# A change to a kernel

A Trainium2 kernel in Tile for eight cores. Each change is traced through the code before it is run; then its result is given, and at the end why.

## The inputs

The reference program's inputs, by name, type and shape, before any split over the cores:

~~~text
x: bfloat16 [64, 256, 256]
adj: bfloat16 [64, 256, 256]
L0_gnn_w_se: bfloat16 [3, 256]
L0_gnn_b_se: bfloat16 [3]
L0_gnn_conv1_w: bfloat16 [256, 256, 1]
L0_gnn_bn1_g: bfloat16 [256]
L0_gnn_bn1_b: bfloat16 [256]
L0_gnn_bn1_m: bfloat16 [256]
L0_gnn_bn1_v: bfloat16 [256]
L0_gnn_conv2_w: bfloat16 [256, 256, 17]
L0_gnn_bn2_g: bfloat16 [256]
L0_gnn_bn2_b: bfloat16 [256]
L0_gnn_bn2_m: bfloat16 [256]
L0_gnn_bn2_v: bfloat16 [256]
L0_gnn_w_msg: bfloat16 [256, 256]
L0_gnn_b_msg: bfloat16 [256]
L0_gnn_w_ih: bfloat16 [768, 512]
L0_gnn_b_ih: bfloat16 [768]
L0_gnn_w_hh: bfloat16 [768, 256]
L0_gnn_b_hh: bfloat16 [768]
L1_gnn_W_rel: bfloat16 [256, 256]
L1_gnn_b_rel: bfloat16 [256]
L1_gnn_W_root: bfloat16 [256, 256]
L1_gnn_ln_gamma: bfloat16 [256]
L1_gnn_ln_beta: bfloat16 [256]
~~~

## The kernel

This version passes the check below. Parts that the changes do not touch are left out, as marked.

~~~python
from concourse import mybir, bass
from concourse.libnrt import PhysicalAddress, get_dma_mask_from_physical, logical_to_physical_core_id
from concourse.masks import make_identity
FP = mybir.dt.float32
BF = mybir.dt.bfloat16
I32 = mybir.dt.int32
ACT = mybir.ActivationFunctionType
OP = mybir.AluOpType
NB = 8
G = 4
EPS = 1e-5
INJECT = (4, 6, 7,)
BEFORE = ("aaaaaaassstttstutstttdessbtudtsedeyddtsyyddeyqdwqsuyddvddwdcsyddcdwcdyvyssdcccccwffwyffvswfwwccwcfcg"
          "cffwggggcffgccckwgckgkwhhggkkkhhhkhlwlhihwh")
AFTER = ("kilhllimliilmlimjjinjjinnjjmmojnonjpooopp")
def input_shard_spec():
    ax = ("core_a", "core_b", "hbm")
    return {"x": (ax, None, None), "adj": (ax, None, None)}
def kernel(tc, ins, outs):
    nc = tc.nc
    out = outs[0]
    groups = [list(range(8))]
    from contextlib import ExitStack
    es = ExitStack()
    with es:
        cst = es.enter_context(tc.sbuf_pool(name="cst", bufs=1))
        wk = es.enter_context(tc.sbuf_pool(name="wk", bufs=2))
        ps = es.enter_context(tc.psum_pool(name="ps", bufs=4))
        tmp_es = ExitStack()
        tmp = tmp_es.enter_context(tc.sbuf_pool(name="tmp", bufs=1))
        def mmt(shape, dt=FP):
            return ps.tile(shape, dt, name="mm", tag="mm", bufs=8)
        def cvt(shape):
            return mmt(shape)
        ident = cst.tile([128, 128], BF, name="ident")
        make_identity(nc, ident[:])
        xn = cst.tile([128, NB, 2, 256], BF, name="xn")
        an = tmp.tile([128, NB, 2, 256], BF, name="an")
        def load_nodes(eng, dst, src, b0, b1):
            eng.dma_start(out=dst[:, b0:b1].rearrange("q b t d -> q b (t d)"),
                          in_=src[b0:b1].rearrange("b (q t) d -> q b (t d)", t=2))
        def load_rows(eng, w, nt, cols, name):
            t = tmp.tile([128, nt, cols], BF, name=name)
            eng.dma_start(out=t[:], in_=w.rearrange("(t p) c -> p t c", p=128))
            return t
        prow = [cst.tile([16, 128], BF, name=f"prow{i}") for i in range(3)]
        pre = ["L0_gnn_"] * 10 + ["L1_gnn_"] * 2
        names = ["bn1_g", "bn1_b", "bn1_m", "bn1_v", "bn2_g", "bn2_b", "bn2_m", "bn2_v",
                 "b_ih", "b_hh", "ln_gamma", "ln_beta"]
        def load_params(eng, which, i):
            r = 0
            for n in which:
                src = ins[pre[n] + names[n]]
                k = src.shape[0] // 128
                eng.dma_start(out=prow[i][r:r + k, :], in_=src.rearrange("(k p) -> k p", p=128))
                r += k
        c2n = tmp.tile([128, 2, 256 * 17], BF, name="c2n")
        sen = cst.tile([3, 256], BF, name="sen")
        bse = cst.tile([128, 3], BF, name="bse")
        bmsg = cst.tile([128, 256], BF, name="bmsg")
        brel = cst.tile([128, 256], BF, name="brel")
        nc.vector.memset(brel[:], 0.0)
        E = mybir.EngineType
        with tc.manual_schedule(engines={E.SP, E.Activation}):
            load_nodes(nc.sync, xn, ins["x"], 0, 2)
            load_params(nc.scalar, range(4), 0)
            nc.gpsimd.dma_start(out=bse[:], in_=ins["L0_gnn_b_se"][:].partition_broadcast(128))
            nc.gpsimd.dma_start(out=sen[:], in_=ins["L0_gnn_w_se"][:, :])
            nc.gpsimd.dma_start(out=bmsg[:], in_=ins["L0_gnn_b_msg"][:].partition_broadcast(128))
            load_params(nc.gpsimd, range(4, 8), 2)
            c1n = load_rows(nc.sync, ins["L0_gnn_conv1_w"].rearrange("o i k -> o (i k)"), 2, 256, "c1n")
            load_nodes(nc.sync, xn, ins["x"], 2, 4)
            msn = load_rows(nc.sync, ins["L0_gnn_w_msg"], 2, 256, "msn")
            load_nodes(nc.sync, an, ins["adj"], 0, 4)
            c2src = ins["L0_gnn_conv2_w"].rearrange("(t p) i k -> t p (i k)", p=128)
            nc.sync.dma_start(out=c2n[:, 0, :], in_=c2src[0])
            nc.sync.dma_start(out=c2n[:, 1, :], in_=c2src[1])
            load_nodes(nc.sync, xn, ins["x"], 4, 8)
            load_nodes(nc.sync, an, ins["adj"], 4, 8)
            ihn = load_rows(nc.sync, ins["L0_gnn_w_ih"], 6, 512, "ihn")
            hhn = load_rows(nc.sync, ins["L0_gnn_w_hh"], 6, 256, "hhn")
            reln = load_rows(nc.sync, ins["L1_gnn_W_rel"], 2, 256, "reln")
            rootn = load_rows(nc.sync, ins["L1_gnn_W_root"], 2, 256, "rootn")
            load_params(nc.gpsimd, range(8, 12), 1)
            nc.gpsimd.dma_start(out=brel[0:1, :], in_=ins["L1_gnn_b_rel"].rearrange("(o d) -> o d", o=1))
        ones_c = cst.tile([128, 1], BF, name="ones_c")
        nc.vector.memset(ones_c[:], 1.0)
        def rsqrt(out_, v, n):
            t = wk.tile([128, n], FP, name="nt", tag=f"nt{n}", bufs=2)
            c = 0.703952253
            nc.vector.tensor_scalar(out_.bitcast(I32), v.bitcast(I32), -0.5, 1595932665.0, OP.mult, OP.add)
            for k0, k1 in ((-1.0, 2.38924456), (-0.5 * c ** 3, 1.5 * c)):
                nc.vector.tensor_mul(t[:], out_, out_)
                nc.vector.scalar_tensor_tensor(t[:], t[:], k0, v, OP.mult, OP.mult)
                nc.vector.scalar_tensor_tensor(out_, t[:], k1, out_, OP.add, OP.mult)
        mhalf = cst.tile([128, 4], FP, name="mhalf")
        nc.vector.memset(mhalf[:], -0.5)
        def rsqrt_pool(out_, v, n):
            nc.gpsimd.tensor_tensor(out_, v, mhalf[:, 0:n], OP.pow)
        pc = cst.tile([128, 32], FP, name="pc")
        bns = cst.tile([128, 8], FP, name="bns")
        gb = cst.tile([128, 8], FP, name="gb")
        def params_bn(k):
            pp = mmt([128, 8], BF)
            nc.tensor.transpose(pp[:], prow[2 * k][0:8, :], ident[0:8, 0:8])
            c = pc[:, 8 * k:8 * k + 8]
            nc.vector.tensor_copy(c, pp[:])
            v = cst.tile([128, 2], FP, name=f"bnv{k}")
            nc.vector.tensor_scalar_add(v[:], c[:, 6:8], EPS)
            rs = cst.tile([128, 2], FP, name=f"bnr{k}")
            rsqrt(rs[:], v[:], 2)
            nc.vector.tensor_mul(bns[:, 2 * k:2 * k + 2], rs[:], c[:, 0:2])
            nc.vector.tensor_mul(v[:], bns[:, 2 * k:2 * k + 2], c[:, 4:6])
            nc.vector.tensor_sub(bns[:, 4 + 2 * k:6 + 2 * k], c[:, 2:4], v[:])
        def quadruple(b0, b1):
            nc.vector.tensor_scalar_mul(xn[:, b0:b1].rearrange("p b t d -> p (b t d)"),
                                        xn[:, b0:b1].rearrange("p b t d -> p (b t d)"), 4.0)
        def params_rest():
            pp = mmt([128, 16], BF)
            nc.tensor.transpose(pp[:], prow[1][:], ident[0:16, 0:16])
            nc.vector.tensor_copy(pc[:, 16:32], pp[:])
            nc.vector.tensor_add(gb[:, 0:4], pc[:, 16:20], pc[:, 22:26])
            nc.vector.tensor_scalar_mul(gb[:, 0:4], gb[:, 0:4], 0.5)
            nc.vector.tensor_scalar_mul(gb[:, 4:6], pc[:, 26:28], 0.5)
            nc.vector.tensor_copy(gb[:, 6:8], pc[:, 20:22])
        evac_n = [0]
        def evac(dst, src, eng=None):
            evac_n[0] += 1
            if eng is nc.vector or (eng is None and evac_n[0] % 2):
                nc.vector.tensor_copy(dst, src)
            else:
                nc.scalar.copy(dst, src)
        xT = cst.tile([128, 2, NB, 256], BF, name="xT")
        aT = cst.tile([128, 2, NB, 256], BF, name="aT")
        def transpose_nodes(dst, src, b, strided, eng):
            p = mmt([128, 2, 2, 2, 128], BF)
            for bb in range(2):
                for t in range(2):
                    for k in range(2):
                        if strided:
                            s = src[:, b + bb, t, k:256:2]
                        else:
                            s = src[:, b + bb, t, k * 128:(k + 1) * 128]
                        nc.tensor.transpose(p[:, k, bb, t, :], s, ident[:])
            evac(dst[:, :, b:b + 2, :], p[:].rearrange("p k b t n -> p k b (t n)"), eng)
        def transpose_w(dst, src, nt, nk):
            per = max(1, 8 // nt)
            for k0 in range(0, nk, per):
                kn = min(per, nk - k0)
                p = mmt([128, per, nt, 128], BF)
                for k in range(kn):
                    for t in range(nt):
                        nc.tensor.transpose(p[:, k, t, :], src[:, t, (k0 + k) * 128:(k0 + k + 1) * 128], ident[:])
                evac(dst[:, k0:k0 + kn, :], p[:, 0:kn].rearrange("p k t n -> p k (t n)"))
                yield
        c1T = cst.tile([128, 2, 256], BF, name="c1T")
        msT = cst.tile([128, 2, 256], BF, name="msT")
        seT = cst.tile([128, 2, 3], BF, name="seT")
        flt = wk.tile([128, 37, 2, 256], BF, name="flt", tag="flt", bufs=1)
        w2 = flt[:, 0:17]
        f12, f21, f23, f32_, f22 = [flt[:, 17 + 4 * j:21 + 4 * j] for j in range(5)]
        w16 = w2[:, 16]
        def taps(k):
            return w2[:, k:k + 13:4]
        def direct(k, n):
            return [w2[:, k + 4 * j] for j in range(n)]
        def comb(f, five):
            return [f[:, j] for j in range(4)] + ([w16] if five else [])
        filt = {(1, 1): direct(0, 5), (1, 2): comb(f12, True), (1, 3): direct(2, 4),
                (2, 1): comb(f21, True), (2, 2): comb(f22, True), (2, 3): comb(f23, False),
                (3, 1): direct(1, 4), (3, 2): comb(f32_, False), (3, 3): direct(3, 4)}
        def prep_conv2():
            c2v = c2n[:].rearrange("p t (i k) -> p t i k", k=17)
            for ot in range(2):
                for k0 in (0, 2, 1, 3, 16):
                    nk = 4 if k0 < 4 else 1
                    p = mmt([128, 4, 2, 128], BF)
                    for j in range(nk):
                        for it in range(2):
                            nc.tensor.transpose(p[:, j, it, :], c2v[:, ot, it * 128:(it + 1) * 128, k0 + 4 * j], ident[:])
                    evac((taps(k0) if nk == 4 else w2[:, 16:17])[:, :, :, ot * 128:(ot + 1) * 128], p[:, 0:nk])
                    if ot == 1 and k0 == 2:
                        nc.vector.tensor_add(f12[:], taps(0), taps(2))
                    yield
            nc.gpsimd.tensor_add(f32_[:], taps(1), taps(3))
            nc.vector.tensor_add(f21[:], taps(0), taps(1))
            nc.vector.tensor_add(f23[:], taps(2), taps(3))
            nc.vector.tensor_add(f22[:], f21[:], f23[:])
        ihT = cst.tile([128, 4, 768], BF, name="ihT")
        hhT = cst.tile([128, 2, 768], BF, name="hhT")
        relw = cst.tile([128, 2, 256], BF, name="relw")
        rootw = cst.tile([128, 2, 256], BF, name="rootw")
        crow = cst.tile([128, 4, 256], BF, name="crow")
        def prep_rest():
            params_rest()
            yield
            yield from transpose_w(hhT, hhn, 6, 2)
            yield from transpose_w(ihT, ihn, 6, 4)
            for k in range(2):
                nc.vector.tensor_scalar(relw[:, k, :], reln[:, k, :], pc[:, 28 + k:29 + k], None, OP.mult)
                nc.vector.tensor_scalar(rootw[:, k, :], rootn[:, k, :], pc[:, 28 + k:29 + k], None, OP.mult)
            bsel = wk.tile([128, 2, 2, 128], BF, name="bsel", tag="q", bufs=2)
            nc.gpsimd.memset(bsel[:], 0.0)
            osel = wk.tile([128, 128], BF, name="osel", tag="tz", bufs=2)
            nc.gpsimd.memset(osel[:], 0.0)
            nc.gpsimd.memset(crow[:], 0.0)
            for q in range(4):
                for k in range(2):
                    nc.gpsimd.tensor_copy(bsel[:, 0, k, 32 * q + 13:32 * q + 14], pc[:, 30 + k:31 + k])
                    nc.gpsimd.tensor_copy(bsel[:, 1, k, 32 * q + 14:32 * q + 15], pc[:, 30 + k:31 + k])
                nc.gpsimd.memset(osel[0:1, 32 * q + 14:32 * q + 15], 1.0)
            yield
            pcr = mmt([128, 256])
            for k in range(2):
                nc.tensor.matmul(pcr[:], bsel[:, 0, k, :], reln[:, k, :], start=(k == 0), stop=False)
                nc.tensor.matmul(pcr[:], bsel[:, 1, k, :], rootn[:, k, :], start=False, stop=False)
            nc.tensor.matmul(pcr[:], osel[:], brel[:], start=False, stop=True)
            for q in range(4):
                nc.vector.tensor_copy(crow[32 * q:32 * q + 32, q, :], pcr[32 * q:32 * q + 32, :])
            yield
        xcv = cst.tile([128, 2, NB, 256], BF, name="xcv")
        xnm = cst.tile([128, 2, NB, 256], BF, name="xnm")
        hp = [cst.tile([128, 2, G, 4, 68], BF, name=f"hp{g}") for g in range(NB // G)]
        lrTs = {}
        sqs = {}
        def conv1(g, first=False):
            b0 = g * G
            h = hp[g]
            nc.gpsimd.memset(h[:, :, :, :, 0:2], 0.0)
            nc.gpsimd.memset(h[:, :, :, :, 66:68], 0.0)
            for b in range(b0, b0 + G, 2):
                transpose_nodes(xT, xn, b, False, nc.scalar if g else nc.vector)
                yield
            if first:
                yield from transpose_w(c1T, c1n, 2, 2)
                params_bn(0)
                yield from transpose_w(msT, msn, 2, 2)
                psp = mmt([128, 2, 4], BF)
                for k in range(2):
                    nc.tensor.transpose(psp[:, k, 0:3], sen[:, k * 128:(k + 1) * 128], ident[0:3, 0:3])
                nc.vector.tensor_copy(seT[:], psp[:, :, 0:3])
                yield
            for b in range(b0, b0 + G, 2):
                for ot in range(2):
                    p = mmt([128, 512])
                    for k in range(2):
                        nc.tensor.matmul(p[:], c1T[:, k, ot * 128:(ot + 1) * 128], xT[:, k, b:b + 2, :],
                                         start=(k == 0), stop=(k == 1))
                    nc.scalar.activation(h[:, ot, b - b0:b - b0 + 2, :, 2:66].rearrange("p b (t e) m -> p (b t) e m", e=2),
                                         p[:].rearrange("p (x m e) -> p x e m", e=2, m=64), ACT.Relu,
                                         bias=bns[:, 4 + ot:5 + ot], scale=bns[:, ot:ot + 1])
                yield
        def seqs(g, u):
            h = hp[g]
            sq = sqs.setdefault(g, {})
            P = [h[:, :, :, c, :].rearrange("p i b m -> p (i b) m") for c in (0, 2, 1, 3)]
            ve, po = nc.vector, nc.gpsimd
            def seq(name, a, bb, la, lb, n, eng, tag=None):
                s = wk.tile([128, 2, G, 68], BF, name="s" + name, tag="s" + (tag or name), bufs=1)
                v = s[:].rearrange("p i b m -> p (i b) m")
                eng.tensor_sub(v[:, :, 0:n], a[:, :, la:la + n], bb[:, :, lb:lb + n])
                sq[name] = s
                return v
            if u == 1:
                d = seq("d01", P[0], P[1], 0, 0, 68, ve, "d")
                v2 = seq("12", P[2], P[3], 0, 0, 68, ve)
                seq("11", d, v2, 0, 0, 68, ve)
                seq("13", d, v2, 1, 0, 67, po)
            elif u == 3:
                d = seq("d12", P[1], P[2], 0, 0, 68, ve, "d")
                v2 = seq("32", P[3], P[0], 0, 1, 67, ve)
                seq("31", d, v2, 0, 0, 67, ve)
                seq("33", d, v2, 1, 0, 67, po)
            else:
                sq["22"] = h[:, :, :, 3, :]
                seq("21", P[1], P[3], 0, 0, 68, po)
                seq("23", P[1], P[3], 1, 0, 67, po)
        def message(g):
            b0 = g * G
            ve, po = nc.vector, nc.gpsimd
            lr = wk.tile([128, 2, 2, G, 32], BF, name="lr", tag="lr", bufs=2)
            nc.gpsimd.memset(lr[:], 0.0)
            sp = mmt([128, 2, G, 4])
            for t in range(2):
                for b in range(G):
                    for k in range(2):
                        nc.tensor.matmul(sp[:, t, b, 0:3], xT[:, k, b0 + b, t * 128:(t + 1) * 128], seT[:, k, :],
                                         start=(k == 0), stop=(k == 1))
            s32 = wk.tile([128, 2 * G, 4], FP, name="sml", tag="sml", bufs=2)
# ... lines 290 to 293 left out
            L = lr[:, 0].rearrange("p t b c -> p (t b) c")
            R = lr[:, 1].rearrange("p t b c -> p (t b) c")
# ... lines 296 to 301 left out
            ss = wk.tile([128, 2 * G, 4], FP, name="ss", tag="ss", bufs=2)
# ... lines 303 to 320 left out
            def msgs(b):
                msg = wk.tile([128, 2, 256], BF, name="msg", tag="msg", bufs=2)
                p = mmt([128, 2, 256])
                for t in range(2):
                    for k in range(2):
                        nc.tensor.matmul(p[:, t, :], xT[:, k, b0 + b, t * 128:(t + 1) * 128], msT[:, k, :],
                                         start=(k == 0), stop=(k == 1))
                nc.vector.tensor_add(msg[:], p[:], bmsg[:].unsqueeze(1).to_broadcast([128, 2, 256]))
                nc.scalar.activation(msg[:], msg[:], ACT.Relu)
                return msg
            def nmp(b, msg, am):
                p = mmt([128, 2, 256])
                for dt in range(2):
                    for t in range(2):
                        nc.tensor.matmul(p[:, dt, :], msg[:, t, dt * 128:(dt + 1) * 128], am[:, t, :],
                                         start=(t == 0), stop=(t == 1))
                nc.scalar.copy(xnm[:, :, b0 + b, :], p[:])
# ... lines 338 to 343 left out
            lrT = wk.tile([128, 2, 256], BF, name="lrT", tag="lrT", bufs=2)
# ... lines 345 to 347 left out
            for b in range(G):
# ... lines 349 to 355 left out
                am = wk.tile([128, 2, 256], BF, name="am", tag="am", bufs=2)
# ... lines 357 to 365 left out
                else:
                    yield
                    if prev is not None:
                        nmp(*prev)
                    yield
                    nmp(b, msg, am)
            yield
        def conv2(g, after=None, last=False):
            b0 = g * G
            sq = sqs[g]
            M = {}
            for u in (1, 3, 2):
                for ot in range(2):
                    cx, cy = cvt([128, 2, G, 64]), cvt([128, G, 64])
                    for v, dst in ((1, cx[:, 0]), (3, cx[:, 1]), (2, cy[:])):
                        f = filt[(u, v)]
                        s = sq[f"{u}{v}"]
                        n, i = 2 * len(f), 0
                        for it in range(2):
                            for j, wt in enumerate(f):
                                nc.tensor.matmul(dst, wt[:, it, ot * 128:(ot + 1) * 128], s[:, it, :, j:j + 64],
                                                 start=(i == 0), stop=(i == n - 1))
                                i += 1
                        if v != 2:
                            yield
                    tq = wk.tile([128, G * 64], FP, name="tq", tag="tq", bufs=2)
                    nc.scalar.activation(tq[:], cy[:].rearrange("p b m -> p (b m)"), ACT.Identity,
                                         bias=bns[:, 6 + ot:7 + ot] if u == 2 else 0.0, scale=bns[:, 2 + ot:3 + ot])
                    m = wk.tile([128, 2, G * 64], BF, name=f"m{u}", tag=f"m{u}", bufs=2 if u != 2 else 1)
                    nc.vector.scalar_tensor_tensor(m[:], cx[:].rearrange("p e b m -> p e (b m)"), bns[:, 2 + ot:3 + ot],
                                                   tq[:].unsqueeze(1).to_broadcast([128, 2, G * 64]), OP.mult, OP.add)
                    M[u, ot] = m
                    if u == 2:
                        for par, uu, op in ((0, 1, OP.add), (1, 3, OP.subtract)):
                            y = M[uu, ot]
                            nc.vector.tensor_tensor(y[:].rearrange("p e x -> p (e x)"),
                                                    m[:].rearrange("p e x -> p (e x)"),
                                                    y[:].rearrange("p e x -> p (e x)"), op)
                            yv = y[:].rearrange("p e (b m) -> p e b m", b=G)
                            (nc.vector if last else nc.gpsimd).tensor_add(
                                yv, yv, xT[:, ot, b0:b0 + G, par * 128:par * 128 + 128].rearrange(
                                    "p b (m e) -> p e b m", e=2))
                            nc.scalar.activation(
                                xcv[:, ot, b0:b0 + G, par * 128:par * 128 + 128].rearrange("p b (m e) -> p e b m", e=2),
                                yv, ACT.Relu)
                    yield
                if after is not None:
                    after(u)
        def stage_f(b, ng):
            N = ng * 256
            srcs_i = [xcv[:, 0, b:b + ng, :], xcv[:, 1, b:b + ng, :], xnm[:, 0, b:b + ng, :], xnm[:, 1, b:b + ng, :]]
            srcs_h = [xT[:, 0, b:b + ng, :], xT[:, 1, b:b + ng, :]]
            def wt(name, dt=BF):
                return wk.tile([128, 512], dt, name=name, tag=name, bufs=2)[:, 0:N]
            q = wk.tile([128, 2, 512], BF, name="q", tag="q", bufs=2)
            def gate(col, ih, hh, extra=None):
                p = mmt([128, 512])[:, 0:N]
                lst = []
                if hh:
                    lst += [(hhT[:, k, col:col + 128], srcs_h[k]) for k in range(2)]
                if ih:
                    lst += [(ihT[:, k, col:col + 128], srcs_i[k]) for k in (2, 3, 0, 1)]
                if extra is not None:
                    lst.append((ident[:], extra))
                for i, (w, s) in enumerate(lst):
                    nc.tensor.matmul(p, w, s, start=(i == 0), stop=(i == len(lst) - 1))
                return p
            for dt in range(2):
                c0 = dt * 128
                phn = gate(512 + c0, False, True)
                ghn = wt("ghn")
                nc.scalar.activation(ghn, phn, ACT.Identity, bias=gb[:, 4 + dt:5 + dt], scale=0.5)
                pr = gate(c0, True, True)
                tr = wt("tr")
                nc.scalar.activation(tr, pr, ACT.Tanh, bias=gb[:, dt:dt + 1], scale=0.5)
                rg = wt("rg")
                nc.vector.scalar_tensor_tensor(rg, tr, 1.0, ghn, OP.add, OP.mult)
                yield
                pz = gate(256 + c0, True, True)
                tz = wt("tz")
                nc.scalar.activation(tz, pz, ACT.Tanh, bias=gb[:, 2 + dt:3 + dt], scale=0.5)
                yield
                pn = gate(512 + c0, True, False, rg if b in INJECT else None)
                if b not in INJECT:
                    nc.vector.tensor_add(pn, pn, rg)
                nn = wt("nn")
                nc.scalar.activation(nn, pn, ACT.Tanh, bias=gb[:, 6 + dt:7 + dt])
                dd = wt("dd")
                xf = xT[:, dt, b:b + ng, :].rearrange("p b n -> p (b n)")
                (nc.gpsimd if b == 0 else nc.vector).tensor_sub(dd, xf, nn)
                nc.vector.scalar_tensor_tensor(q[:, dt, 0:N], tz, -1.0, dd, OP.add, OP.mult)
                yield
            st = wk.tile([128, 4, 6], FP, name="st", tag="st", bufs=2)
            mv = wk.tile([128, 4, 2], FP, name="mv", tag="mv", bufs=2)
            nmr = wk.tile([128, 4], FP, name="nmr", tag="nmr", bufs=2)
            y = wk.tile([128, 2, 2, 256], BF, name="y", tag="y", bufs=2)
            x1n = wk.tile([128, 2, 2, 256], BF, name="x1n", tag="x1n", bufs=3)
            hn = wk.tile([128, 2, 2, 256], BF, name="hn", tag="hn", bufs=2)
            va = [None] * ng
            rsd = [None] * ng
            for bb in range(ng):
                va[bb] = wk.tile([128, 2, 2], FP, name="va", tag="va", bufs=3)
                rsd[bb] = wk.tile([128, 2, 2], FP, name="rsd", tag="rsd", bufs=3)
# ... lines 469 to 497 left out
        def stage_k(b, ng, last=False):
            lrT = lrTs[b // G]
            mine = wk.tile([128, 2, 512], BF, name="mine", tag="mine", bufs=2)
            st2 = wk.tile([128, 4, 6], FP, name="st2", tag="st2", bufs=2)
            mv2 = wk.tile([128, 4, 2], FP, name="mv2", tag="mv2", bufs=2)
            rs2 = wk.tile([128, 4], FP, name="rs2", tag="rs2", bufs=2)
            va2 = wk.tile([128, 4], FP, name="va2", tag="va2", bufs=2)
            hT, ag, w = [None, None], [None, None], [None, None]
            def stats(lo, n):
                for i in range(lo, lo + n):
                    nc.vector.bn_stats(st2[:, i, :], w[i // 2][:, i % 2, :])
                    nc.vector.bn_aggr(mv2[:, i, :], st2[:, i, :])
                nc.vector.tensor_scalar_add(va2[:, lo:lo + n], mv2[:, lo:lo + n, 1], EPS)
                rsqrt_pool(rs2[:, lo:lo + n], va2[:, lo:lo + n], n)
            def norm(lo, n):
                for i in range(lo, lo + n):
                    bb, t = i // 2, i % 2
                    nc.vector.tensor_scalar(mine[:, bb, t * 256:(t + 1) * 256], w[bb][:, t, :],
                                            mv2[:, i, 0:1], rs2[:, i:i + 1], OP.subtract, OP.mult)
            for bb in range(ng):
                w[bb], hn = held.pop(b + bb)
                p = mmt([128, 2, 2, 128], BF)
                for t in range(2):
                    for k in range(2):
                        nc.tensor.transpose(p[:, k, t, :], hn[:, t, k * 128:(k + 1) * 128], ident[:])
                hT[bb] = wk.tile([128, 2, 256], BF, name="hT", tag="hT", bufs=3)
                nc.scalar.copy(hT[bb][:], p[:].rearrange("p k t n -> p k (t n)"))
                pa = mmt([128, 2, 256])
                for dt in range(2):
                    for t in range(2):
                        nc.tensor.matmul(pa[:, dt, :], hn[:, t, dt * 128:(dt + 1) * 128], aT[:, t, b + bb, :],
                                         start=(t == 0), stop=(t == 1))
                ag[bb] = wk.tile([128, 2, 256], BF, name="ag", tag="ag", bufs=3)
                nc.scalar.copy(ag[bb][:], pa[:])
                yield
            m = 2 * ng
            for bb in range(ng):
                pcv = mmt([128, 2, 256])
                for t in range(2):
                    i = bb * 2 + t
                    for k in range(2):
                        nc.tensor.matmul(pcv[:, t, :], hT[bb][:, k, t * 128:(t + 1) * 128], rootw[:, k, :],
                                         start=(k == 0), stop=False)
                    nc.tensor.matmul(pcv[:, t, :], lrT[:, 0, t * 128:(t + 1) * 128], crow[:, (b + bb) % G, :],
                                     start=False, stop=False)
                    for k in range(2):
# ... lines 544 to 564 left out
        def open_exchange(areas):
            aps, keys = [], []
            for recv, sends in areas:
                o = 0
                for b, n, t in sends:
                    wd = 512 if t is None else 256
                    aps.append(recv[:, o:o + 8 * n * wd].rearrange("p (r b f) -> p r b f", r=8, b=n))
                    keys.append((b, t))
                    o += 8 * n * wd
            cc = x_es[0].enter_context(tc.collective(replica_groups=groups, shared_outs=aps, sems=2 * len(aps)))
            for j, (key, ap) in enumerate(zip(keys, aps)):
                slots[key] = (cc, ap, cc.sems[2 * j], cc.sems[2 * j + 1])
        def send(b, n, src, t=None):
            cc, ap, sem, done = slots[b, t]
            ov = out.rearrange("(r b) (q t) d -> b q r (t d)", b=NB, t=2)
            if t is not None:
                ov = ov[:, :, :, t * 256:(t + 1) * 256]
            for arm in tc.SwitchCoreId([E.Pool, E.SP], n=128):
# ... lines 583 to 594 left out
                else:
# ... lines 596 to 599 left out
                    for bb in range(n):
                        nc.sync.dma_start(out=ov[b + bb][:, 1:8, :], in_=ap[:, 1:8, bb, :])
        def step(g_, n=1):
            for _ in range(n):
                try:
                    next(g_)
                except StopIteration:
                    return False
            return True
        def seq_pieces(g):
            for u in (1, 3, 2):
                seqs(g, u)
                yield
        def quads():
            quadruple(0, 4)
            yield
            quadruple(4, 8)
            yield
        def bn2():
            params_bn(1)
            yield
        gens = {"a": conv1(0, True), "s": message(0), "t": prep_conv2(), "u": seq_pieces(0), "b": bn2(),
                "d": conv2(0), "v": seq_pieces(1), "e": conv1(1), "y": prep_rest(), "w": message(1), "q": quads(),
                "c": conv2(1, last=True),
                "f": stage_f(0, 2), "g": stage_f(2, 2), "h": stage_f(4, 2), "i": stage_f(6, 1), "j": stage_f(7, 1),
                "k": stage_k(0, 2), "l": stage_k(2, 2), "m": stage_k(4, 1), "n": stage_k(5, 1), "o": stage_k(6, 1),
                "p": stage_k(7, 1, True)}
        def run(order):
            for ch in order:
                step(gens[ch])
        with tc.manual_schedule(engines={E.PE, E.DVE, E.Activation, E.Pool}):
            run(BEFORE)
            tmp_es.close()
            late = es.enter_context(tc.sbuf_pool(name="late", bufs=1, reuse_waits="tile"))
            recv_a = late.tile([128, 4 * 4096], BF, name="recv_a")
            recv_b = wk.tile([128, 4 * 4096], BF, name="recv_b", tag="flt", bufs=1)
# ... lines 636 to 642 left out
~~~

## The check

Each version is built for the chip and then run in the instruction-level simulator with its race detector on. The run must end, and the outputs must be finite and agree with the reference within bounds. A version can fail by a data race, a semaphore race, a deadlock, NaN or inf, wrong values, a read of memory that it has not written, or a refusal by the build. The simulator fills memory that was never written with NaN and refuses most reads of bytes that still belong to an earlier tile. Tile gives a tile its slot at its first write; tiles of one tag take their slots in the order in which the code first writes them, while other ready work may be reordered; a deadlock over slots is found when the kernel is built.

## Change 1, to the kernel above

~~~diff
--- before.py
+++ after.py
@@ -9,10 +9,12 @@
 NB = 8
 G = 4
 EPS = 1e-5
+ORDER3 = [(u, v) for u in (1, 3, 2) for v in (1, 3, 2)]
+SUMS_POOL = (4, 7)
 INJECT = (4, 6, 7,)
-BEFORE = ("aaaaaaassstttstutstttdessbtudtsedeyddtsyyddeyqdwqsuyddvddwdcsyddcdwcdyvyssdcccccwffwyffvswfwwccwcfcg"
-          "cffwggggcffgccckwgckgkwhhggkkkhhhkhlwlhihwh")
-AFTER = ("kilhllimliilmlimjjinjjinnjjmmojnonjpooopp")
+BEFORE = ("aaaaaqaassstutsttbtsttetsuetsutrreseysrdydyrryytdwudrydsdysruddsdsdruwwsrvddvdddwcddyqdwvvcccccffwwf"
+          "wfcvfcfcccycgvccfccfgccwggwgwfghkfhgghwhkkggkkhkhkwlihhwilhlh")
+AFTER = ("kllilimlijlmimjjjimmjnjinnjoonjnpooopp")
 def input_shard_spec():
     ax = ("core_a", "core_b", "hbm")
     return {"x": (ax, None, None), "adj": (ax, None, None)}
@@ -39,8 +41,8 @@
         def load_nodes(eng, dst, src, b0, b1):
             eng.dma_start(out=dst[:, b0:b1].rearrange("q b t d -> q b (t d)"),
                           in_=src[b0:b1].rearrange("b (q t) d -> q b (t d)", t=2))
-        def load_rows(eng, w, nt, cols, name):
-            t = tmp.tile([128, nt, cols], BF, name=name)
+        def load_rows(eng, w, nt, cols, name, tag=None):
+            t = tmp.tile([128, nt, cols], BF, name=name, tag=tag or name)
             eng.dma_start(out=t[:], in_=w.rearrange("(t p) c -> p t c", p=128))
             return t
         prow = [cst.tile([16, 128], BF, name=f"prow{i}") for i in range(3)]
@@ -54,7 +56,7 @@
                 k = src.shape[0] // 128
                 eng.dma_start(out=prow[i][r:r + k, :], in_=src.rearrange("(k p) -> k p", p=128))
                 r += k
-        c2n = tmp.tile([128, 2, 256 * 17], BF, name="c2n")
+        c2n = tmp.tile([128, 9 * 4 * 256], BF, name="c2n", tag="c2n")[:, 0:2 * 256 * 17].rearrange("p (t f) -> p t f", t=2)
         sen = cst.tile([3, 256], BF, name="sen")
         bse = cst.tile([128, 3], BF, name="bse")
         bmsg = cst.tile([128, 256], BF, name="bmsg")
@@ -79,8 +81,8 @@
             load_nodes(nc.sync, an, ins["adj"], 4, 8)
             ihn = load_rows(nc.sync, ins["L0_gnn_w_ih"], 6, 512, "ihn")
             hhn = load_rows(nc.sync, ins["L0_gnn_w_hh"], 6, 256, "hhn")
-            reln = load_rows(nc.sync, ins["L1_gnn_W_rel"], 2, 256, "reln")
-            rootn = load_rows(nc.sync, ins["L1_gnn_W_root"], 2, 256, "rootn")
+            reln = load_rows(nc.sync, ins["L1_gnn_W_rel"], 2, 256, "reln", "c1n")
+            rootn = load_rows(nc.sync, ins["L1_gnn_W_root"], 2, 256, "rootn", "msn")
             load_params(nc.gpsimd, range(8, 12), 1)
             nc.gpsimd.dma_start(out=brel[0:1, :], in_=ins["L1_gnn_b_rel"].rearrange("(o d) -> o d", o=1))
         ones_c = cst.tile([128, 1], BF, name="ones_c")
@@ -99,6 +101,7 @@
             nc.gpsimd.tensor_tensor(out_, v, mhalf[:, 0:n], OP.pow)
         pc = cst.tile([128, 32], FP, name="pc")
         bns = cst.tile([128, 8], FP, name="bns")
+        hb = cst.tile([128, 2], FP, name="hb")
         gb = cst.tile([128, 8], FP, name="gb")
         def params_bn(k):
             pp = mmt([128, 8], BF)
@@ -112,6 +115,8 @@
             nc.vector.tensor_mul(bns[:, 2 * k:2 * k + 2], rs[:], c[:, 0:2])
             nc.vector.tensor_mul(v[:], bns[:, 2 * k:2 * k + 2], c[:, 4:6])
             nc.vector.tensor_sub(bns[:, 4 + 2 * k:6 + 2 * k], c[:, 2:4], v[:])
+            if k:
+                nc.vector.tensor_scalar_mul(hb[:], bns[:, 6:8], 0.5)
         def quadruple(b0, b1):
             nc.vector.tensor_scalar_mul(xn[:, b0:b1].rearrange("p b t d -> p (b t d)"),
                                         xn[:, b0:b1].rearrange("p b t d -> p (b t d)"), 4.0)
@@ -170,7 +175,7 @@
                 (2, 1): comb(f21, True), (2, 2): comb(f22, True), (2, 3): comb(f23, False),
                 (3, 1): direct(1, 4), (3, 2): comb(f32_, False), (3, 3): direct(3, 4)}
         def prep_conv2():
-            c2v = c2n[:].rearrange("p t (i k) -> p t i k", k=17)
+            c2v = c2n.rearrange("p t (i k) -> p t i k", k=17)
             for ot in range(2):
                 for k0 in (0, 2, 1, 3, 16):
                     nk = 4 if k0 < 4 else 1
@@ -186,6 +191,20 @@
             nc.vector.tensor_add(f21[:], taps(0), taps(1))
             nc.vector.tensor_add(f23[:], taps(2), taps(3))
             nc.vector.tensor_add(f22[:], f21[:], f23[:])
+        filt3 = {}
+        def prep_sums():
+            sums = tmp.tile([128, 9, 2, 2, 256], BF, name="sums", tag="c2n")
+            combs = {(1, 2): f12, (2, 1): f21, (2, 2): f22, (2, 3): f23, (3, 2): f32_}
+            for i, (u, v) in enumerate(ORDER3):
+                f = filt[u, v]
+                if (u, v) in combs:
+                    ev_, od = combs[u, v][:, 0:3:2], combs[u, v][:, 1:4:2]
+                else:
+                    k = {(1, 1): 0, (1, 3): 2, (3, 1): 1, (3, 3): 3}[u, v]
+                    ev_, od = w2[:, k:k + 9:8], w2[:, k + 4:k + 13:8]
+                (nc.gpsimd if i in SUMS_POOL else nc.vector).tensor_add(sums[:, i], ev_, od)
+                filt3[u, v] = (f[0::2], f[1::2], [sums[:, i, 0], sums[:, i, 1]] + f[4:5])
+                yield
         ihT = cst.tile([128, 4, 768], BF, name="ihT")
         hhT = cst.tile([128, 2, 768], BF, name="hhT")
         relw = cst.tile([128, 2, 256], BF, name="relw")
@@ -220,14 +239,15 @@
             yield
         xcv = cst.tile([128, 2, NB, 256], BF, name="xcv")
         xnm = cst.tile([128, 2, NB, 256], BF, name="xnm")
-        hp = [cst.tile([128, 2, G, 4, 68], BF, name=f"hp{g}") for g in range(NB // G)]
+        hp = [cst.tile([128, 2, G, 2, 2, 2, 34], BF, name=f"hp{g}") for g in range(NB // G)]
         lrTs = {}
         sqs = {}
         def conv1(g, first=False):
             b0 = g * G
             h = hp[g]
-            nc.gpsimd.memset(h[:, :, :, :, 0:2], 0.0)
-            nc.gpsimd.memset(h[:, :, :, :, 66:68], 0.0)
+            hv = h[:].rearrange("p i b t d e r -> p (i b t d e) r")
+            nc.gpsimd.memset(hv[:, :, 0:1], 0.0)
+            nc.gpsimd.memset(hv[:, :, 33:34], 0.0)
             for b in range(b0, b0 + G, 2):
                 transpose_nodes(xT, xn, b, False, nc.scalar if g else nc.vector)
                 yield
@@ -246,35 +266,50 @@
                     for k in range(2):
                         nc.tensor.matmul(p[:], c1T[:, k, ot * 128:(ot + 1) * 128], xT[:, k, b:b + 2, :],
                                          start=(k == 0), stop=(k == 1))
-                    nc.scalar.activation(h[:, ot, b - b0:b - b0 + 2, :, 2:66].rearrange("p b (t e) m -> p (b t) e m", e=2),
-                                         p[:].rearrange("p (x m e) -> p x e m", e=2, m=64), ACT.Relu,
+                    nc.scalar.activation(h[:, ot, b - b0:b - b0 + 2, :, :, :, 1:33].rearrange("p b t d e r -> p (b t) (d e) r"),
+                                         p[:].rearrange("p (x r y) -> p x y r", y=4, r=32), ACT.Relu,
                                          bias=bns[:, 4 + ot:5 + ot], scale=bns[:, ot:ot + 1])
                 yield
         def seqs(g, u):
             h = hp[g]
             sq = sqs.setdefault(g, {})
-            P = [h[:, :, :, c, :].rearrange("p i b m -> p (i b) m") for c in (0, 2, 1, 3)]
+            P = [h[:, :, :, c % 2, :, c // 2, :].rearrange("p i b d r -> p (i b) d r") for c in range(4)]
             ve, po = nc.vector, nc.gpsimd
-            def seq(name, a, bb, la, lb, n, eng, tag=None):
-                s = wk.tile([128, 2, G, 68], BF, name="s" + name, tag="s" + (tag or name), bufs=1)
-                v = s[:].rearrange("p i b m -> p (i b) m")
-                eng.tensor_sub(v[:, :, 0:n], a[:, :, la:la + n], bb[:, :, lb:lb + n])
-                sq[name] = s
-                return v
-            if u == 1:
-                d = seq("d01", P[0], P[1], 0, 0, 68, ve, "d")
-                v2 = seq("12", P[2], P[3], 0, 0, 68, ve)
-                seq("11", d, v2, 0, 0, 68, ve)
-                seq("13", d, v2, 1, 0, 67, po)
-            elif u == 3:
-                d = seq("d12", P[1], P[2], 0, 0, 68, ve, "d")
-                v2 = seq("32", P[3], P[0], 0, 1, 67, ve)
-                seq("31", d, v2, 0, 0, 67, ve)
-                seq("33", d, v2, 1, 0, 67, po)
+            def sub(tag, a, bb, la, lb, eng):
+                s = wk.tile([128, 2, G, 2, 34], BF, name="s" + tag, tag="s" + tag, bufs=1 if tag == "d" else 2)
+                v = s[:].rearrange("p i b d r -> p (i b) d r")
+                if la == lb:
+                    eng.tensor_sub(v, a, bb)
+                else:
+                    for d in range(2):
+                        n = 34 - d
+                        x, y = [z[:, :, d ^ l, d & l:(d & l) + n] for z, l in ((a, la), (bb, lb))]
+                        eng.tensor_sub(v[:, :, d, 0:n], x, y)
+                return s, v
+            def triple(w, s, v, eng):
+                S = wk.tile([128, 2, G, 2, 34], BF, name=f"S{w}", tag=f"S{w}", bufs=2)
+                x = S[:].rearrange("p i b d r -> p (i b) d r")
+                n = 34 if len(filt[u, w]) == 5 else 33
+                eng.tensor_sub(x[:, :, 0, 0:n], v[:, :, 0, 0:n], v[:, :, 1, 0:n])
+                eng.tensor_sub(x[:, :, 1, 0:33], v[:, :, 0, 1:34], v[:, :, 1, 0:33])
+                sq[f"{u}{w}"] = (S[:, :, :, 0, :], s, S[:, :, :, 1, :])
+            if u == 2:
+                triple(2, h[:, :, :, 1, 1, 1, :], P[3], ve)
+                s1, v1 = sub("1", P[1], P[3], 0, 0, ve)
+                triple(1, s1[:, :, :, 1, :], v1, ve)
+                yield
+                s3, v3 = sub("3", P[1], P[3], 1, 0, po)
+                triple(3, s3[:, :, :, 1, :], v3, po)
             else:
-                sq["22"] = h[:, :, :, 3, :]
-                seq("21", P[1], P[3], 0, 0, 68, po)
-                seq("23", P[1], P[3], 1, 0, 67, po)
+                sd, d = sub("d", P[0 if u == 1 else 1], P[1 if u == 1 else 2], 0, 0, ve)
+                s2, v2 = sub("2", P[2], P[3], 0, 0, ve) if u == 1 else sub("2", P[3], P[0], 0, 1, ve)
+                s1, v1 = sub("1", d, v2, 0, 0, ve)
+                triple(1, s1[:, :, :, 1, :], v1, ve)
+                yield
+                s3, v3 = sub("3", d, v2, 1, 0, po)
+                triple(3, s3[:, :, :, 1, :], v3, po)
+                triple(2, s2[:, :, :, 1, :], v2, ve)
+            yield
         def message(g):
             b0 = g * G
             ve, po = nc.vector, nc.gpsimd
@@ -376,38 +411,43 @@
             M = {}
             for u in (1, 3, 2):
                 for ot in range(2):
-                    cx, cy = cvt([128, 2, G, 64]), cvt([128, G, 64])
-                    for v, dst in ((1, cx[:, 0]), (3, cx[:, 1]), (2, cy[:])):
-                        f = filt[(u, v)]
-                        s = sq[f"{u}{v}"]
-                        n, i = 2 * len(f), 0
-                        for it in range(2):
-                            for j, wt in enumerate(f):
-                                nc.tensor.matmul(dst, wt[:, it, ot * 128:(ot + 1) * 128], s[:, it, :, j:j + 64],
-                                                 start=(i == 0), stop=(i == n - 1))
-                                i += 1
+                    cx, c2, cy = cvt([128, 2, 2, G, 32]), cvt([128, 3, G, 32]), cvt([128, 2, G, 32])
+                    for v in (1, 3, 2):
+                        e = v // 2
+                        dsts = (c2[:, 0], c2[:, 2], c2[:, 1]) if v == 2 else (cx[:, 0, e], cy[:, e], cx[:, 1, e])
+                        fa, fb, fs = filt3[u, v]
+                        for f, s, dst in zip((fa, fs, fb), sq[f"{u}{v}"], dsts):
+                            n, i = 2 * len(f), 0
+                            for it in range(2):
+                                for j, wt in enumerate(f):
+                                    nc.tensor.matmul(dst, wt[:, it, ot * 128:(ot + 1) * 128], s[:, it, :, j:j + 32],
+                                                     start=(i == 0), stop=(i == n - 1))
+                                    i += 1
                         if v != 2:
                             yield
-                    tq = wk.tile([128, G * 64], FP, name="tq", tag="tq", bufs=2)
-                    nc.scalar.activation(tq[:], cy[:].rearrange("p b m -> p (b m)"), ACT.Identity,
-                                         bias=bns[:, 6 + ot:7 + ot] if u == 2 else 0.0, scale=bns[:, 2 + ot:3 + ot])
-                    m = wk.tile([128, 2, G * 64], BF, name=f"m{u}", tag=f"m{u}", bufs=2 if u != 2 else 1)
-                    nc.vector.scalar_tensor_tensor(m[:], cx[:].rearrange("p e b m -> p e (b m)"), bns[:, 2 + ot:3 + ot],
-                                                   tq[:].unsqueeze(1).to_broadcast([128, 2, G * 64]), OP.mult, OP.add)
+                    sc = bns[:, 2 + ot:3 + ot]
+                    tq = wk.tile([128, 3, G * 32], FP, name="tq", tag="tq", bufs=2)
+                    nc.scalar.activation(tq[:], c2[:].rearrange("p x b r -> p x (b r)"), ACT.Identity,
+                                         bias=hb[:, ot:ot + 1] if u == 2 else 0.0, scale=sc)
+                    ry = wk.tile([128, 2, G * 32], BF, name="ry", tag="ry", bufs=2)
+                    nc.vector.scalar_tensor_tensor(ry[:], cy[:].rearrange("p e b r -> p e (b r)"), sc,
+                                                   tq[:, 2].unsqueeze(1).to_broadcast([128, 2, G * 32]), OP.mult, OP.add)
+                    m = wk.tile([128, 2, 2, G * 32], BF, name=f"m{u}", tag=f"m{u}", bufs=2 if u != 2 else 1)
+                    for e in range(2):
+                        nc.vector.scalar_tensor_tensor(m[:, :, e], cx[:, :, e].rearrange("p d b r -> p d (b r)"), sc,
+                                                       tq[:, 0:2], OP.mult, OP.add)
+                    nc.vector.tensor_add(m[:], m[:], ry[:].unsqueeze(1).to_broadcast([128, 2, 2, G * 32]))
                     M[u, ot] = m
                     if u == 2:
                         for par, uu, op in ((0, 1, OP.add), (1, 3, OP.subtract)):
                             y = M[uu, ot]
-                            nc.vector.tensor_tensor(y[:].rearrange("p e x -> p (e x)"),
-                                                    m[:].rearrange("p e x -> p (e x)"),
-                                                    y[:].rearrange("p e x -> p (e x)"), op)
-                            yv = y[:].rearrange("p e (b m) -> p e b m", b=G)
-                            (nc.vector if last else nc.gpsimd).tensor_add(
-                                yv, yv, xT[:, ot, b0:b0 + G, par * 128:par * 128 + 128].rearrange(
-                                    "p b (m e) -> p e b m", e=2))
-                            nc.scalar.activation(
-                                xcv[:, ot, b0:b0 + G, par * 128:par * 128 + 128].rearrange("p b (m e) -> p e b m", e=2),
-                                yv, ACT.Relu)
+                            flat = "p d e x -> p (d e x)"
+                            nc.vector.tensor_tensor(y[:].rearrange(flat), m[:].rearrange(flat), y[:].rearrange(flat), op)
+                            yv = y[:].rearrange("p d e (b r) -> p (d e) b r", b=G)
+                            def rows(t):
+                                return t[:, ot, b0:b0 + G, par * 128:par * 128 + 128].rearrange("p b (r y) -> p y b r", y=4)
+                            (nc.vector if last else nc.gpsimd).tensor_add(yv, yv, rows(xT))
+                            nc.scalar.activation(rows(xcv), yv, ACT.Relu)
                     yield
                 if after is not None:
                     after(u)
@@ -438,7 +478,7 @@
                 pr = gate(c0, True, True)
                 tr = wt("tr")
                 nc.scalar.activation(tr, pr, ACT.Tanh, bias=gb[:, dt:dt + 1], scale=0.5)
-                rg = wt("rg")
+                rg = tr
                 nc.vector.scalar_tensor_tensor(rg, tr, 1.0, ghn, OP.add, OP.mult)
                 yield
                 pz = gate(256 + c0, True, True)
@@ -450,7 +490,7 @@
                     nc.vector.tensor_add(pn, pn, rg)
                 nn = wt("nn")
                 nc.scalar.activation(nn, pn, ACT.Tanh, bias=gb[:, 6 + dt:7 + dt])
-                dd = wt("dd")
+                dd = nn
                 xf = xT[:, dt, b:b + ng, :].rearrange("p b n -> p (b n)")
                 (nc.gpsimd if b == 0 else nc.vector).tensor_sub(dd, xf, nn)
                 nc.vector.scalar_tensor_tensor(q[:, dt, 0:N], tz, -1.0, dd, OP.add, OP.mult)
@@ -520,14 +560,14 @@
                 for t in range(2):
                     for k in range(2):
                         nc.tensor.transpose(p[:, k, t, :], hn[:, t, k * 128:(k + 1) * 128], ident[:])
-                hT[bb] = wk.tile([128, 2, 256], BF, name="hT", tag="hT", bufs=3)
+                hT[bb] = wk.tile([128, 2, 256], BF, name="hT", tag="hT", bufs=2)
                 nc.scalar.copy(hT[bb][:], p[:].rearrange("p k t n -> p k (t n)"))
                 pa = mmt([128, 2, 256])
                 for dt in range(2):
                     for t in range(2):
                         nc.tensor.matmul(pa[:, dt, :], hn[:, t, dt * 128:(dt + 1) * 128], aT[:, t, b + bb, :],
                                          start=(t == 0), stop=(t == 1))
-                ag[bb] = wk.tile([128, 2, 256], BF, name="ag", tag="ag", bufs=3)
+                ag[bb] = wk.tile([128, 2, 256], BF, name="ag", tag="ag", bufs=2)
                 nc.scalar.copy(ag[bb][:], pa[:])
                 yield
             m = 2 * ng
@@ -608,8 +648,7 @@
             return True
         def seq_pieces(g):
             for u in (1, 3, 2):
-                seqs(g, u)
-                yield
+                yield from seqs(g, u)
         def quads():
             quadruple(0, 4)
             yield
@@ -618,7 +657,7 @@
         def bn2():
             params_bn(1)
             yield
-        gens = {"a": conv1(0, True), "s": message(0), "t": prep_conv2(), "u": seq_pieces(0), "b": bn2(),
+        gens = {"a": conv1(0, True), "s": message(0), "t": prep_conv2(), "r": prep_sums(), "u": seq_pieces(0), "b": bn2(),
                 "d": conv2(0), "v": seq_pieces(1), "e": conv1(1), "y": prep_rest(), "w": message(1), "q": quads(),
                 "c": conv2(1, last=True),
                 "f": stage_f(0, 2), "g": stage_f(2, 2), "h": stage_f(4, 2), "i": stage_f(6, 1), "j": stage_f(7, 1),
~~~

### Trace

1. The hunks in order.
- Constants: `ORDER3`, `SUMS_POOL`, new `BEFORE` and `AFTER` strings.
- `load_rows` gains `tag`; `c2n` grows to 9216 elements, viewed as 8704; `reln` takes the slot of `c1n`, `rootn` that of `msn`.
- `hb` [128, 2], written in `params_bn(1)`.
- `prep_sums` ("r"): `sums` in the `c2n` slot, table `filt3`.
- `hp` becomes [128, 2, G, 2, 2, 2, 34], with new memsets and a new conv1 evacuation.
- `seqs`: `sub` (tags sd, s1, s2, s3) and `triple` (tags S1 to S3).
- `conv2`: PSUM tiles cx, c2, cy; new `tq`, `ry`, `m`.
- `stage_f`: `rg = tr`, `dd = nn`. `stage_k`: `hT` and `ag` drop to 2 buffers.
- `seq_pieces` becomes `yield from`; generator "r" is added.

2. Slot sharing in `tmp`. The SP load of `reln` waits until `c1n` is released, which needs the c1T transposes in step 3 of "a". Those need only `c1n`, which SP loaded earlier, and PE work before them that needs the first x loads, also earlier on SP. After `reln` SP has only `rootn` in the load block, waiting on `msn`, released in step 4 of "a". No cycle closes here.

3. `sums` against `c2n`. Size: 9·2·2·256 = 9216, equal to the allocation; 2·256·17 = 8704 fits within it. Walking `BEFORE`, t steps 1 to 10 (all transposes of `c2n`) come before the first r, so the slot can be released. Step 11 of t (f32_, f21, f23, f22) comes after r5 and before r6. r6 is (3,2), the first user of f32_; r7 to r9 use f21, f23 and f22. f12 comes from t7, before r3. For k=3 the slices `w2[:, 3:12:8]` and `w2[:, 7:16:8]` select 3, 11 and 7, 15, which are the even and odd taps. Filters exist before use.

4. Order of r, u, d, v, c. conv2 has 18 steps, and both d and c occur 18 times in `BEFORE`. d1 follows r3; d7 needs r4, d8 r5, d9 r6, and r7 precedes d7; r9 precedes d11. u occurs six times: u1 and u2 before d1, u4 before d4, u5 before d7, u6 before d11. Since d8 needs "33" and u4 writes it, that holds. Then c13 needs "21", written at v5, which precedes c8. The last c precedes `tmp_es.close()`, so `sums` is not read after its pool closes.

5. Do the two-slot tags deadlock? s1 is written at u1, u3, u5, v1, v3, v5. u5 waits for the tile of u1, whose matmul readers are d1 and d4, and d6 precedes u5. v1 waits for u3's tile (d7, d10), both earlier. v2 needs S2 of u4 (d9, d12), both earlier. v3 needs s1 of u5 (d13, d16) and v4 needs S2 of u5 (d15, d18); d18 precedes v3. v5 needs c1 and c4; c7 precedes it. Each slot wait is met by earlier work.

6. PSUM. cx is 2·2·4·32 floats = 2048 bytes, one bank; c2 is 1536 and cy 1024. The Trainium skill's PSUM page says a starting matmul clears the written bits of a whole bank and not the data. In `zip((fa, fs, fb), ...)` each group runs to its stop before the next one starts, so no open sum is overwritten. cx and cy stay open over three steps; with c and d overlapping at c1, d16 to d18, about five of eight slots are held. Transient tiles still have slots.

7. Layout of `hp`. Column q = 4r+y with y = 2d+e is written at [d, e, r+1]. The old position M = m+2 becomes M = 2R+d, R from 0 to 33; pads R=0 and R=33 replace M=0, 1, 66, 67. All 34 entries are written. P[c] takes t = c%2 and e = c//2, the same four phases. Merging i and b is regular (stride 272 times 4).

8. Algebra of `conv2`. fs·X1 + fa·(X0−X1) gives the even outputs; fs·X1 + fb·(X0 shifted − X1) the odd ones. `hb` is half the bias and enters through both `tq[:, 0:2]` and `tq[:, 2]`, so it adds to the full bias. m [d, e, x] and broadcast `ry` [e, x] agree. With five taps fa reads j up to 2, columns 2:34; with four, columns end at 33.

9. Who writes the last element of each shifted difference? In `sub`, when la and lb differ, `n = 34 - d`, so for d=1 only `v[:, :, 1, 0:33]` is written and R=33 is not. The users are s2 for u=3 (`sub("2", P[3], P[0], 0, 1, ve)`) and the three s3 tiles. Question: does anything read R=33 of d=1?
- s3 tiles: their filters (1,3), (3,3), (2,3) have four taps. `triple` takes n=33 and reads v[1] at 0:33; the second line reads v[0] at 1:34, all written. Matmuls read s3[1] at columns up to 32. Closed.
- s2, u=3, through `triple(2, ...)`: (3,2) has four taps, n=33. Closed.
- s2, u=3, through `sub("3", d, v2, 1, 0, po)`: for d=1, y is v2[1] at 0:33. Closed.
- s2, u=3, through `s1, v1 = sub("1", d, v2, 0, 0, ve)`: la equals lb, so `eng.tensor_sub(v, a, bb)` runs over the full [8, 2, 34] view. It reads v2[:, :, 1, 33], eight elements per partition that no instruction wrote. The old "31" stopped at n = 67, exactly short of this element (M=67).

10. Which bytes are they, and how far do they spread? At u3 v2 is the second tile of tag s2; the first, from u=1, is still wanted by d3 and d6, though u3 precedes d1. So this is the other slot of a two-slot tag in `wk`, written for the first time. The bytes hold the simulator's NaN. s1[1, 33] would become NaN only if such a read went unreported. `triple(1, ...)` for (3,1), four taps, reads v[1] only at 0:33, and the matmuls stop at column 32, so the NaN would not reach an output. The read itself happens on every schedule, on every core, in step u3.

11. Correction to step 4: "32" and "33" for u=3 are written at u4, but s2 itself and s1 belong to u3, because both precede the first yield. The finding in steps 9 and 10 uses u3 and stands.

12. Remaining places. `rg = tr` and `dd = nn` are elementwise in place over the same view; `tr` now lives to the `pn` step, and f, g, h, i do not hold more than two at once. `hT` with 2 slots: k has seven steps before the first l, and l six before m1; part of `stage_k` is left out, so nothing more is said there. `quadruple(0, 4)` follows the first transposes. Space: s and S tags grow by 4352 bytes, tq by 1024, ry by 1024; rg, dd, hT and ag give back 6144, and `tmp` shrinks by 1024, so in sum the space does not grow.

13. Forecast. Order, slots, banks and algebra hold. The one fault is the full-width subtraction for u=3, which reads v2 at d=1, R=33 before anything wrote it. It is certain on every schedule and comes before any output. Since the poisoned element is dropped downstream, a pass is possible only if such an unused read goes unreported. The forecast is a read of never-written memory.

Verdict before the run: it reads memory that it has not written, or goes out of bounds (chance of passing: 27 in 100).

### Result

The version read memory that it had not written, or went out of bounds.

~~~text
concourse.bass_interp.WorkerFailure: Worker process crashed during simulation: 1 (exit code 1), 2 (exit code 1), 3 (exit code 1), 4 (exit code 1), 5 (exit code 1), 6 (exit code 1), 7 (exit code 1), 8 (exit code 1)
Worker 1 raised RuntimeError: Attempt to read data for sbuf tensor s2_505 (id: 65) accessed memory that's partially uninitialized
(The other workers' errors are in this exception's `raised`, and on stderr.)
~~~

## Trying a fix

Step 9 of the trace already found this fault. The tile s2_505 of the message is `s2` for u=3: `sub("2", P[3], P[0], 0, 1, ve)` leaves d=1, R=33 unwritten, and `sub("1", d, v2, 0, 0, ve)` reads all 34. All eight workers crashed; the printed line is from worker 1.

~~~diff
--- before.py
+++ after.py
@@ -279,5 +279,5 @@
                 s = wk.tile([128, 2, G, 2, 34], BF, name="s" + tag, tag="s" + tag, bufs=1 if tag == "d" else 2)
                 v = s[:].rearrange("p i b d r -> p (i b) d r")
-                if la == lb:
+                if la == lb and (u, tag) != (3, "1"):
                     eng.tensor_sub(v, a, bb)
                 else:
~~~

For u=3 the tile `s1` now goes through the loop, which with la = lb = 0 reads d=0 at 0:34 and d=1 at 0:33, all written. Its own d=1, R=33 stays unwritten, but (3,1) has four taps, so `triple` and the matmuls stop before it. One more Vector instruction per group and no space are added. Left-out lines, the new order and bfloat16 rounding, which the crash hid, remain the risk. Chance of passing: 85 in 100.

The patched version passed the check.

The run confirms that the read was the fault the check stopped at, and the rest of the change passes with it; the patched version was not run on a chip. The patch cures the fault, since the unwritten element is no longer read. It adds no ordering, undoes no line of the change, and costs one more Vector instruction per group. The printed code shows no other place to mend.

## Why change 1 failed

The deciding rule is the check's: a Vector instruction's read of bytes that were never written fails the version, even where the result is dropped. In the earlier kernel the bound 67 in `seq("31", d, v2, 0, 0, 67, ve)` stopped before the element that `seq("32", P[3], P[0], 0, 1, 67, ve)` left unwritten. By the code, a chip would compute a stray value that reaches no output; no chip was run.

The trace in hindsight. Step 9 decided it and holds: columns 0:33 of row d=1 written, 34 read, and a survey of the other readers that leaves the `sub("1", ...)` call alone. Step 10 rightly places the read in u3, before d1, and shows that the element is dropped afterwards. The result settles the doubt left in step 13, whether an unused read is reported: it is. In step 12 the claim about the `tr` buffers was asserted without a walk, and the part on `stage_k` stopped at left-out lines. The trace named no second fault, and the patched version passes with the slot, bank and ordering changes of steps 2 to 8 unchanged.

To carry over. When a change alters which part of a tile is written or read, as this re-layout did by replacing individual subtraction lengths by one helper, compare each producer's written columns with the columns that every consumer reads, even where the extra result is later discarded.
